# A change to a kernel

A Trainium2 kernel in Tile. Each change is traced through the code before it is run; then its result is given, and at the end why.

## The reference

~~~python
import numpy as np
import jax
import jax.numpy as jnp
def _softmax(x, axis=-1):
    return jax.nn.softmax(x, axis=axis)
def _gelu(x):
    return jax.nn.gelu(x, approximate=True)
def _silu(x):
    return jax.nn.silu(x)
def _sigmoid(x):
    return jax.nn.sigmoid(x)
def _layernorm(x, axis=-1, eps=1e-05):
    m = jnp.mean(x, axis=axis, keepdims=True)
    v = jnp.var(x, axis=axis, keepdims=True)
    return (x - m) / jnp.sqrt(v + eps)
def _scatter_add(tgt, idx, src, axis=0):
    return tgt.at[idx].add(src)
def _segment_sum(src, seg, n):
    return jax.ops.segment_sum(src, seg, n)
kernel_name = 'mk_macaron_d1_jaxref_r8_19b785'
def setup_inputs(seed: int=0):
    np.random.seed(seed)
    _w = jnp.asarray
    def _L0_attn_setup():
        import jax, jax.numpy as jnp
        from jax import lax
        import numpy as np
        D_MODEL, D_INNER, D_STATE, D_CONV, DT_RANK = (128, 256, 16, 4, 64)
        B, L = (2, 128)
        key = jax.random.key(seed)
        ks = jax.random.split(key, 10)
        s = lambda *sh: 1.0 / np.sqrt(sh[0])
        return {'x': jax.random.normal(ks[0], (B, L, D_MODEL), jnp.float32), 'W_in': jax.random.normal(ks[1], (D_MODEL, 2 * D_INNER), jnp.float32) * s(D_MODEL), 'conv_w': jax.random.normal(ks[2], (D_INNER, D_CONV), jnp.float32) * s(D_CONV), 'conv_b': jax.random.normal(ks[3], (D_INNER,), jnp.float32) * 0.1, 'W_x': jax.random.normal(ks[4], (D_INNER, DT_RANK + 2 * D_STATE), jnp.float32) * s(D_INNER), 'W_dt': jax.random.normal(ks[5], (DT_RANK, D_INNER), jnp.float32) * s(DT_RANK), 'b_dt': jax.random.uniform(ks[6], (D_INNER,), jnp.float32, -4.0, -2.0), 'A_log': jnp.log(jnp.broadcast_to(jnp.arange(1, D_STATE + 1, dtype=jnp.float32), (D_INNER, D_STATE))), 'D_param': jnp.ones((D_INNER,), jnp.float32), 'W_out': jax.random.normal(ks[7], (D_INNER, D_MODEL), jnp.float32) * s(D_INNER)}
    _L0_attn_in = _L0_attn_setup()
    def _L0_ffn_setup():
        import jax, jax.numpy as jnp
        import numpy as np
        B, S, H = (2, 128, 128)
        E, F = (8, 512)
        GATE_TEMP = 0.1
        key = jax.random.key(seed)
        ks = jax.random.split(key, 6)
        s_h = 1.0 / np.sqrt(H)
        s_f = 1.0 / np.sqrt(F)
        return {'hidden_states': jax.random.normal(ks[0], (B, S, H), dtype=jnp.float32), 'w_router': jax.random.normal(ks[1], (H, E), dtype=jnp.float32) * s_h, 'w_gating': jax.random.normal(ks[2], (H, E), dtype=jnp.float32) * s_h, 'w_gate': jax.random.normal(ks[3], (E, H, F), dtype=jnp.float32) * s_h, 'w_up': jax.random.normal(ks[4], (E, H, F), dtype=jnp.float32) * s_h, 'w_down': jax.random.normal(ks[5], (E, F, H), dtype=jnp.float32) * s_f}
    _L0_ffn_in = _L0_ffn_setup()
    _d = {'L0_attn_x': _L0_attn_in['x'], 'L0_attn_W_in': _L0_attn_in['W_in'], 'L0_attn_conv_w': _L0_attn_in['conv_w'], 'L0_attn_conv_b': _L0_attn_in['conv_b'], 'L0_attn_W_x': _L0_attn_in['W_x'], 'L0_attn_W_dt': _L0_attn_in['W_dt'], 'L0_attn_b_dt': _L0_attn_in['b_dt'], 'L0_attn_A_log': _L0_attn_in['A_log'], 'L0_attn_D_param': _L0_attn_in['D_param'], 'L0_attn_W_out': _L0_attn_in['W_out'], 'L0_ffn_w_router': _L0_ffn_in['w_router'], 'L0_ffn_w_gating': _L0_ffn_in['w_gating'], 'L0_ffn_w_gate': _L0_ffn_in['w_gate'], 'L0_ffn_w_up': _L0_ffn_in['w_up'], 'L0_ffn_w_down': _L0_ffn_in['w_down']}
    _x0 = _d['L0_attn_x']
    _d['L0_attn_x'] = jax.random.normal(jax.random.fold_in(jax.random.key(seed), 1), (4, 1024, 128), dtype=_x0.dtype)
    del _x0
    return _d
def reference(L0_attn_x, L0_attn_W_in, L0_attn_conv_w, L0_attn_conv_b, L0_attn_W_x, L0_attn_W_dt, L0_attn_b_dt, L0_attn_A_log, L0_attn_D_param, L0_attn_W_out, L0_ffn_w_router, L0_ffn_w_gating, L0_ffn_w_gate, L0_ffn_w_up, L0_ffn_w_down):
    def _L0_attn_ref(x, W_in, conv_w, conv_b, W_x, W_dt, b_dt, A_log, D_param, W_out):
        import jax, jax.numpy as jnp
        from jax import lax
        import numpy as np
        D_MODEL, D_INNER, D_STATE, D_CONV, DT_RANK = (128, 256, 16, 4, 64)
        B, L = (2, 128)
        b, l, _ = x.shape
        d_inner, d_conv = conv_w.shape
        dt_rank = W_dt.shape[0]
        d_state = A_log.shape[1]
        xz = x @ W_in
        xs, z = jnp.split(xz, 2, axis=-1)
        xp = jnp.pad(xs, ((0, 0), (d_conv - 1, 0), (0, 0))).transpose(0, 2, 1)
        xc = lax.conv_general_dilated(xp, conv_w[:, None, :], (1,), 'VALID', feature_group_count=d_inner, dimension_numbers=('NCH', 'OIH', 'NCH'))
        xc = jax.nn.silu(xc.transpose(0, 2, 1) + conv_b)
        dbl = xc @ W_x
        dt = jax.nn.softplus(dbl[..., :dt_rank] @ W_dt + b_dt)
        Bm = dbl[..., dt_rank:dt_rank + d_state]
        Cm = dbl[..., dt_rank + d_state:]
        A = -jnp.exp(A_log)
        dA = jnp.exp(dt[..., None] * A)
        dBx = (dt * xc)[..., None] * Bm[:, :, None, :]
        def step(h, inp):
            dA_t, dBx_t, C_t = inp
            h = dA_t * h + dBx_t
            y = jnp.einsum('bdn,bn->bd', h, C_t)
            return (h, y)
        h0 = jnp.zeros((b, d_inner, d_state), x.dtype)
        _, ys = lax.scan(step, h0, (dA.transpose(1, 0, 2, 3), dBx.transpose(1, 0, 2, 3), Cm.transpose(1, 0, 2)))
        y = ys.transpose(1, 0, 2) + xc * D_param
        y = y * jax.nn.silu(z)
        return y @ W_out
    def _L0_ffn_ref(hidden_states, w_router, w_gating, w_gate, w_up, w_down):
        import jax, jax.numpy as jnp
        import numpy as np
        B, S, H = (2, 128, 128)
        E, F = (8, 512)
        GATE_TEMP = 0.1
        x = hidden_states
        router_probs = jax.nn.softmax(jnp.einsum('bsh,he->bse', x, w_router), axis=-1)
        gate_weights = jax.nn.softmax(jnp.einsum('bsh,he->bse', x, w_gating) / GATE_TEMP, axis=-1)
        g = jnp.einsum('bsh,ehf->ebsf', x, w_gate)
        u = jnp.einsum('bsh,ehf->ebsf', x, w_up)
        h = jax.nn.silu(g) * u
        expert_out = jnp.einsum('ebsf,efh->ebsh', h, w_down)
        cw = router_probs * gate_weights
        cw = cw / (jnp.sum(cw, axis=-1, keepdims=True) + 1e-09)
        out = jnp.einsum('ebsh,bse->bsh', expert_out, cw)
        return out
    x = L0_attn_x
    x = x + 0.5 * _L0_ffn_ref(_layernorm(x, axis=-1), L0_ffn_w_router, L0_ffn_w_gating, L0_ffn_w_gate, L0_ffn_w_up, L0_ffn_w_down)
    x = x + _L0_attn_ref(_layernorm(x, axis=-1), L0_attn_W_in, L0_attn_conv_w, L0_attn_conv_b, L0_attn_W_x, L0_attn_W_dt, L0_attn_b_dt, L0_attn_A_log, L0_attn_D_param, L0_attn_W_out)
    x = x + 0.5 * _L0_ffn_ref(_layernorm(x, axis=-1), L0_ffn_w_router, L0_ffn_w_gating, L0_ffn_w_gate, L0_ffn_w_up, L0_ffn_w_down)
    return x
_drawn_inputs = setup_inputs
def setup_inputs(seed=0):
    import zlib
    import numpy as np
    out = dict(_drawn_inputs(seed))
    spreads = {'L0_attn_D_param': (1.0, 0.2)}
    factors = {}
    for name, (base, spread) in spreads.items():
        noise = np.random.default_rng([zlib.crc32(name.encode()), seed]).standard_normal(out[name].shape)
        drawn = base * np.exp(spread * noise) if base else spread * noise
        out[name] = jnp.asarray(drawn.astype(out[name].dtype))
    for name, factor in factors.items():
        out[name] = (out[name] * factor).astype(out[name].dtype)
    return out
~~~

## The kernel

This version passes the check below.

~~~python
from contextlib import ExitStack
import concourse.bass as bass
import concourse.tile as tile
from concourse import mybir
from concourse.masks import make_identity
from concourse._compat import with_exitstack
F32 = mybir.dt.float32
F32R = mybir.dt.float32r
AF = mybir.ActivationFunctionType
ALU = mybir.AluOpType
AX = mybir.AxisListType
ET = mybir.EngineType
PSUM = bass.MemoryType.PSUM
DRAM = bass.MemoryType.DRAM
LAG = 8
HB = 10
LAG = 8
HB = 10
BIG = 10
TMP = 3
TOL = 0.4
START = (80, 152, 256, 352, 456, 552, 656, 752)
N0 = 36
SPR = 1.56
EPI = 130
XP = 23
BU = -4
TIGHT = (-22, -19, -15, -13)
LOOSE = (-47, -38, -32, -29)
WIDE = (0, 24, 24, 24, 24, 24, 24, 24)
EARLY = (0, 3, 3, 3, 3, 3, 1, 3)
LATE = (7, 15, 15, 15, 15, 15, 15, 15)
NA = 1
TA = 3
AP = 19
CWT = 10
XS = 9
SP = 28
CV = 8
TAPS = (0, 2, 8, 10)
DF = 35
GT = 4
PO = 10
POW = 4
WL = 2
WS = 3
SPL2 = 115
CWT0 = 11
FENDS = {0: 12, 1: 13, 9: 13, 15: 12}
OUT = 3
SL = 0.5
CAP = 5.1
class Plan:
    def __init__(self):
        self.pe = self.act = self.dve = self.pool = 0.0
        self.table = None
        self.hi, self.lo = [], []
        self.reader = None
        self.locks = []
        self.spare = []
    def on_pe(self, cost, after=0.0):
        self.pe = max(self.pe, after) + cost
        return self.pe + 0.1
    def on_act(self, cost, after=0.0, table=None):
        self.act = max(self.act, after)
        if table and table != self.table:
            self.act += 1.29
            self.table = table
        self.act += cost
        return self.act + 0.1
    def on_pool(self, cost, after):
        self.pool = max(self.pool, after)
        self.locks.append((self.pool, self.pool + cost))
        self.pool += cost
        return self.pool + 0.1
    def unlocked(self, t):
        for a, b in self.locks[-12:]:
            if a <= t < b:
                return b
        return t
    def act_put(self, fn, cost, ready, first=False):
        it = [fn, cost, ready, False, None]
        self.spare.insert(0 if first else len(self.spare), it)
        return it
    def act_fill(self, limit):
        while self.spare and max(self.act, self.spare[0][2]) + self.spare[0][1] <= limit:
            self.act_run()
    def act_run(self):
        it = self.spare.pop(0)
        it[3], it[4] = True, self.on_act(it[1], it[2])
        it[0]()
    def act_need(self, it):
        while not it[3]:
            self.act_run()
        return it[4]
    def put(self, fn, cost, ready=0.0, low=False):
        it = [fn, cost, max(ready, 0.0), False]
        (self.lo if low else self.hi).append(it)
        return it
    def run(self, it):
        q = self.hi if it in self.hi else self.lo
        q.remove(it)
        it[3] = True
        self.dve = max(self.dve, it[2])
        if it[1] == 1.21:
            self.dve = self.unlocked(self.dve)
            self.pool = max(self.pool, self.dve + it[1])
        self.dve += it[1]
        it.append(self.dve + 0.1)
        it[0]()
    def pick(self):
        for it in self.hi:
            if it[2] <= self.dve:
                return it
        if self.lo and self.lo[0][2] <= self.dve:
            return self.lo[0]
        c = self.hi + self.lo[:1]
        return min(c, key=lambda it: it[2]) if c else None
    def fill(self, limit):
        while True:
            it = self.pick()
            if it is None or max(self.dve, it[2]) >= limit:
                return
            self.run(it)
    def need(self, done):
        while not done():
            assert self.hi or self.lo
            self.run(self.hi[0] if self.hi else self.lo[0])
    def need_lo(self, left):
        while len(self.lo) > left:
            self.run(self.lo[0])
    def now(self, fn, cost, ready, slack):
        self.fill(ready - slack)
        self.dve = max(self.dve, ready) + cost
        fn()
        return self.dve + 0.1
@with_exitstack
def tile_macaron_mamba_moe(
    ctx: ExitStack,
    tc: tile.TileContext,
    x_in: bass.AP,
    W_in: bass.AP,
    conv_w: bass.AP,
    conv_b: bass.AP,
    W_x: bass.AP,
    W_dt: bass.AP,
    b_dt: bass.AP,
    A_log: bass.AP,
    D_param: bass.AP,
    W_out: bass.AP,
    w_router: bass.AP,
    w_gating: bass.AP,
    w_gate: bass.AP,
    w_up: bass.AP,
    w_down: bass.AP,
    out: bass.AP,
):
    nc = tc.nc
    V, G, S, T = nc.vector, nc.gpsimd, nc.scalar, nc.tensor
    NB, L, H = x_in.shape
    E, _, F = w_gate.shape
    DI = conv_w.shape[0]
    NS = A_log.shape[1]
    R = W_dt.shape[0]
    TB = 512
    J = TB // 128
    NBLK = NB * L // TB
    BPB = L // TB
    FC = F // 128
    ND = DI // 128
    NE2 = 2 * E
    P = 128
    xf = x_in.rearrange("b l h -> (b l) h")
    of = out.rearrange("b l h -> (b l) h")
    const = ctx.enter_context(tc.tile_pool(name="const", bufs=1))
    sb = ctx.enter_context(tc.tile_pool(name="sb", bufs=1))
    ps = ctx.enter_context(tc.tile_pool(name="ps", bufs=1, space=PSUM))
    dr = ctx.enter_context(tc.tile_pool(name="dr", bufs=2, space=DRAM))
    plan = Plan()
    def big(name):
        return sb.tile([P, 2, TB], F32, tag="big", bufs=BIG, name=name)
    def misc(name):
        plan.need(lambda: plan.reader is None or plan.reader[3])
        return ps.tile([P, TB], F32, tag="misc", bufs=1, name=name)
    assert NBLK == 8
    order = [(1, 0), (1, 1), (1, 2), (1, 3), (2, 0), (1, 4), (2, 1), (1, 5), (2, 2), (1, 6), (1, 7)]
    order += [(2, k) for k in range(3, NBLK)]
    xt, fed, mixed = {}, set(), set()
    def load_x(k):
        t = sb.tile([P, J, H], F32, tag="x", bufs=6, name=f"x_{k}")
        nc.sync.dma_start(
            out=t, in_=xf[k * TB : (k + 1) * TB, :].rearrange("(j p) h -> p j h", p=P)
        )
        xt[k] = t
    load_x(0)
    ident = const.tile([P, P], F32, name="ident")
    make_identity(nc, ident)
    nhalf = const.tile([P, J], F32, name="nhalf")
    V.memset(nhalf, -0.5)
    eps5 = const.tile([P, J], F32, name="eps5")
    eps9 = const.tile([P, J], F32, name="eps9")
    minus = const.tile([P, J], F32, name="minus")
    V.memset(eps5, 1e-5)
    V.memset(eps9, 1e-9)
    V.memset(minus, -1.0)
    wrg = sb.tile([P, P], F32, tag="tmp", bufs=TMP, name="wrg")
    V.memset(wrg, 0.0)
    nc.sync.dma_start(out=wrg[:, 0:E], in_=w_router)
    nc.sync.dma_start(out=wrg[:, E:NE2], in_=w_gating)
    wrg_h = const.tile([P, P], F32R, name="wrg_h")
    wrg_l = const.tile([P, P], F32R, name="wrg_l")
    V.tensor_copy(wrg_h, wrg)
    V.tensor_tensor(wrg_l, wrg, wrg_h.bitcast(F32), ALU.subtract)
    wh, wl, wd, raws = {}, {}, {}, {}
    def load_expert(e):
        tag, bufs = (("xc", 1), ("y", 2))[e % 3 > 0]
        raw = sb.tile([P, 2, F], F32, tag=tag, bufs=bufs, name=f"wraw_{e}")
        nc.sync.dma_start(out=raw[:, 0, :], in_=w_gate[e])
        nc.sync.dma_start(out=raw[:, 1, :], in_=w_up[e])
        wd[e] = const.tile([P, FC * H], F32, name=f"wd_{e}")
        nc.sync.dma_start(
            out=wd[e].rearrange("p (c h) -> p c h", c=FC),
            in_=w_down[e].rearrange("(c p) h -> p c h", p=P),
        )
        wh[e] = const.tile([P, 2, F], F32R, name=f"wh_{e}")
        wl[e] = const.tile([P, 2, F], F32R, name=f"wl_{e}")
        raws[e] = raw
    def split_expert(e):
        raw = raws.pop(e)
        if e == 0:
            V.tensor_copy(wh[e], raw)
            V.tensor_tensor(wl[e], raw, wh[e].bitcast(F32), ALU.subtract)
        else:
            S.copy(wh[e], raw)
            G.tensor_tensor(wl[e], raw, wh[e].bitcast(F32), ALU.subtract)
    w_in_sb = const.tile([P, 2 * DI], F32, name="w_in_sb")
    w_x_sb = const.tile([P, ND, R + 2 * NS], F32, name="w_x_sb")
    w_dt_sb = const.tile([R, DI], F32, name="w_dt_sb")
    w_out_sb = const.tile([P, ND, H], F32, name="w_out_sb")
    cw_sb = const.tile([P, ND, 4], F32, name="cw_sb")
    cb_sb = const.tile([P, ND], F32, name="cb_sb")
    bdt_sb = const.tile([P, ND], F32, name="bdt_sb")
    A_sb = const.tile([P, ND, NS], F32, name="A_sb")
    D_sb = const.tile([P, ND], F32, name="D_sb")
    st_sb = const.tile([P, ND, NS], F32, name="st_sb")
    def load_mamba():
        nc.sync.dma_start(out=w_in_sb, in_=W_in)
        nc.sync.dma_start(out=w_x_sb, in_=W_x.rearrange("(d p) n -> p d n", p=P))
        nc.sync.dma_start(out=w_dt_sb, in_=W_dt)
        nc.sync.dma_start(out=w_out_sb, in_=W_out.rearrange("(d p) n -> p d n", p=P))
        nc.sync.dma_start(out=cw_sb, in_=conv_w.rearrange("(d p) n -> p d n", p=P))
        nc.sync.dma_start(out=A_sb, in_=A_log.rearrange("(d p) n -> p d n", p=P))
        for t, a in ((cb_sb, conv_b), (bdt_sb, b_dt), (D_sb, D_param)):
            nc.sync.dma_start(out=t, in_=a.rearrange("(d p) -> p d", p=P))
    def norm_stats(src, name, d):
        st = sb.tile([P, J, 6], F32, tag="st", bufs=2, name=f"st_{name}")
        mv = sb.tile([P, J, 2], F32, tag="mv", bufs=2, name=f"mv_{name}")
        rs = sb.tile([P, J], F32, tag="rs", bufs=2, name=f"rs_{name}")
        for j in range(J):
            V.bn_stats(st[:, j, :], src[:, j, :])
        for j in range(J):
            V.bn_aggr(mv[:, j, :], st[:, j, :])
        nb = sb.tile([P, J], F32, tag="nb", bufs=2, name=f"nb_{name}")
        G.tensor_tensor(rs, mv[:, :, 1], eps5, ALU.add)
        G.tensor_tensor(rs, rs, nhalf, ALU.pow)
        G.tensor_tensor(nb, mv[:, :, 0], rs, ALU.mult)
        G.tensor_tensor(nb, nb, minus, ALU.mult)
        d["rs"], d["nb"], d["nb_at"] = rs, nb, plan.on_pool(2.2, plan.dve)
    def normalize(src, rs, nb, name, at):
        xn = sb.tile([P, J, H], F32, tag="xn", bufs=2, name=f"xn_{name}")
        for j in range(J):
            S.activation(
                xn[:, j, :], src[:, j, :], AF.Identity,
                bias=nb[:, j : j + 1], scale=rs[:, j : j + 1],
            )
        return xn, plan.on_act(0.385 * J, at)
    def transposed(xn, name, after):
        pt = misc(f"pt_{name}")
        for j in range(J):
            T.transpose(pt[:, j * P : (j + 1) * P], xn[:, j, :], ident)
        return pt, plan.on_pe(0.11 * J, after)
    ffn = {}
    silu_at, h_at = {}, {}
    def ffn_events(s):
        kind, k = order[s]
        d = ffn[s] = {}
        nm = f"f{kind}_{k}"
        def ln():
            plan.need(lambda: kind == 1 or k in mixed)
            plan.put(lambda: norm_stats(xt[k], nm, d), 1.15)
        def nrm():
            plan.need(lambda: "nb" in d)
            d["xn"], d["xn_at"] = normalize(xt[k], d["rs"], d["nb"], nm, d["nb_at"])
        def tr():
            pt, at = transposed(d["xn"], nm, d["xn_at"])
            xh = d["xh"] = sb.tile([P, TB], F32R, tag="xh", bufs=2, name=f"xh_{nm}")
            xl = sb.tile([P, TB], F32R, tag="xl", bufs=2, name=f"xl_{nm}")
            S.copy(xh, pt)
            def low():
                V.tensor_tensor(xl, pt, xh.bitcast(F32), ALU.subtract)
                d["xl"] = xl
            plan.reader = d["low"] = plan.put(low, 0.6, plan.on_act(0.6, at))
        def logits():
            plan.need(lambda: "xl" in d)
            xh, xl = d["xh"], d["xl"]
            lt = misc(f"lt_{nm}")
            T.matmul(lt, wrg_h, xh, start=True, stop=False)
            T.matmul(lt, wrg_h, xl, start=False, stop=False)
            T.matmul(lt, wrg_l, xh, start=False, stop=True)
            ls = d["ls"] = sb.tile([NE2, TB], F32, tag="tmp", bufs=TMP, name=f"ls_{nm}")
            S.copy(ls, lt[0:NE2, :])
            d["ls_at"] = plan.on_act(0.65, plan.on_pe(0.7, d["low"][4]))
        def logits2():
            ls = d["ls"]
            lg = misc(f"lg_{nm}")
            for j in range(J):
                T.transpose(
                    lg[:, j * NE2 : (j + 1) * NE2], ls[:, j * P : (j + 1) * P], ident[0:NE2, 0:NE2]
                )
            lv = lg[:, 0 : J * NE2].rearrange("p (j s e) -> p j s e", j=J, s=2)
            mx = sb.tile([P, J, 2], F32, tag="mx", bufs=2, name=f"mx_{nm}")
            ex = sb.tile([P, J, 2, E], F32, tag="ex", bufs=2, name=f"ex_{nm}")
            def shift():
                V.tensor_reduce(mx, lv, AX.X, ALU.max)
                V.tensor_tensor(
                    ex, lv, mx.unsqueeze(3).to_broadcast([P, J, 2, E]), ALU.subtract
                )
                d["ex"] = ex
            plan.reader = plan.put(shift, 0.3, plan.on_pe(0.3, d["ls_at"]))
        def burst():
            if "exp" in d:
                return
            plan.need(lambda: "ex" in d)
            ex = d["ex"]
            S.activation(ex[:, :, 0, :], ex[:, :, 0, :], AF.Exp)
            S.activation(ex[:, :, 1, :], ex[:, :, 1, :], AF.Exp, scale=10.0)
            d["exp"] = ex
            plan.put(cw1, 0.25, plan.on_act(0.3, 0.0, "exp"))
        def cw1():
            ex = d["exp"]
            sm = sb.tile([P, J, 2], F32, tag="sm", bufs=2, name=f"sm_{nm}")
            c = sb.tile([P, J, E], F32, tag="cw", bufs=2, name=f"cw_{nm}")
            cs = sb.tile([P, J], F32, tag="cs", bufs=2, name=f"cs_{nm}")
            V.tensor_reduce(sm, ex, AX.X, ALU.add)
            pr = sb.tile([P, J], F32, tag="pr", bufs=2, name=f"pr_{nm}")
            G.tensor_tensor(c, ex[:, :, 0, :], ex[:, :, 1, :], ALU.mult)
            G.tensor_tensor(pr, sm[:, :, 0], sm[:, :, 1], ALU.mult)
            G.tensor_tensor(pr, pr, eps9, ALU.mult)
            def cw2():
                V.tensor_reduce(cs, c, AX.X, ALU.add)
                G.tensor_tensor(cs, cs, pr, ALU.add)
                G.tensor_tensor(cs, cs, cs, ALU.add)
                plan.put(cw3, 0.2, plan.on_pool(0.6, plan.dve + 0.1))
            def cw3():
                V.reciprocal(cs, cs)
                G.tensor_tensor(c, c, cs.unsqueeze(2).to_broadcast([P, J, E]), ALU.mult)
                d["cw"] = c
                d["cw_at"] = plan.on_pool(0.4, plan.dve + 0.1)
            plan.put(cw2, 0.25, plan.on_pool(1.0, plan.dve + 0.1))
        def cwt():
            plan.need(lambda: "cw" in d)
            pt = misc(f"cwt_{nm}")
            for j in range(J):
                T.transpose(pt[0:E, j * P : (j + 1) * P], d["cw"][:, j, :], ident)
            ct = sb.tile([E, TB], F32, tag="tmp", bufs=TMP, name=f"ct_{nm}")
            S.copy(ct, pt[0:E, :])
            plan.on_act(0.62, plan.on_pe(0.44, d["cw_at"]))
            cd = d["cd"] = dr.tile([E, TB], F32, tag="cd", bufs=2, name=f"cd_{nm}")
            nc.sync.dma_start(out=cd, in_=ct)
            for e in range(2):
                load_cw(s, e)
        if s == 0:
            return [(0, ln), (0, nrm), (0, tr), (1, logits), (3, logits2), (4, burst), (CWT0, cwt)]
        ln_at, nrm_at, tr_at, lg_at = TIGHT if s in (4, len(order) - 1) else LOOSE
        return [
            (ln_at, ln), (nrm_at, nrm), (tr_at, tr), (lg_at, logits), (lg_at + 2, logits2),
            (lg_at + 3, lambda: riders.append(burst)), (BU, burst), (CWT, cwt),
        ]
    def load_cw(s, e):
        d = ffn[s]
        kind, k = order[s]
        t = sb.tile([P, TB], F32, tag="cwb", bufs=3, name=f"cwb_{kind}_{k}_{e}")
        nc.sync.dma_start(out=t, in_=d["cd"][e, :].partition_broadcast(P))
        d["cwb", e] = t
    def split(s, e):
        return s * E + e >= SPL2
    def gu(s, c):
        d = ffn[s]
        kind, k = order[s]
        e, f = divmod(c, FC)
        assert e not in raws
        plan.need(lambda: "xl" in d)
        nm = f"{kind}_{k}_{c}"
        cols = slice(f * P, (f + 1) * P)
        pg = ps.tile([P, TB], F32, tag="pg", bufs=2, name=f"pg_{nm}")
        pu = ps.tile([P, TB], F32, tag="pu", bufs=2, name=f"pu_{nm}")
        if f == 2 and split(s, e):
            w = d["wds", e] = sb.tile([P, 2, FC * H], F32R, tag="big", bufs=BIG, name=f"wds_{s}_{e}")
            V.tensor_copy(w[:, 0, :], wd[e])
            V.tensor_tensor(w[:, 1, :], wd[e], w[:, 0, :].bitcast(F32), ALU.subtract)
        q = c % 2
        if q == 0:
            d["hp"] = sb.tile([P, 2, TB], F32, tag="h", bufs=HB // 2, name=f"h_{nm}")
        h = d["hp"]
        g = s * GPS * FC + c
        for i, o in ((0, pg), (1, pu)):
            T.matmul(o, wh[e][:, i, cols], d["xh"], start=True, stop=False)
            T.matmul(o, wh[e][:, i, cols], d["xl"], start=False, stop=False)
            T.matmul(o, wl[e][:, i, cols], d["xh"], start=False, stop=True)
        t = plan.on_pe(0.69, silu_at.get(g - 2, 0.0))
        plan.act_fill(t + TOL - (1.29 if plan.table != "silu" else 0.0))
        if f == FC - 1:
            for w in list(ffn.values()):
                if "take" in w:
                    plan.act_need(w["take"])
        S.activation(h[:, q, :], pg, AF.Silu)
        t = plan.on_act(0.55, t, "silu")
        silu_at[g] = t
        t = max(t, plan.on_pe(0.69, h_at.get(g - 2, 0.0)))
        def mul():
            V.tensor_tensor(h[:, q, :], h[:, q, :], pu, ALU.mult)
        h_at[g] = d["h_at", c] = plan.now(mul, 0.62, t, SL)
        if q == 1:
            if split(s, e):
                hh = sb.tile([P, 2, TB], F32R, tag="h", bufs=HB // 2, name=f"hh_{nm}")
                hl = sb.tile([P, 2, TB], F32R, tag="big", bufs=BIG, name=f"hl_{nm}")
                V.tensor_copy(hh, h)
                V.tensor_tensor(hl, h, hh.bitcast(F32), ALU.subtract)
                plan.dve += 1.9
                d["h_at", c - 1] = d["h_at", c] = plan.dve + 0.1
                d["h", c - 1] = hh[:, 0, :], hl[:, 0, :]
                d["h", c] = hh[:, 1, :], hl[:, 1, :]
            else:
                d["h", c - 1] = (h[:, 0, :],)
                d["h", c] = (h[:, 1, :],)
    def down(s, c):
        d = ffn[s]
        kind, k = order[s]
        e, f = divmod(c, FC)
        if f == 0:
            for o in list(ffn.values()):
                if "take" in o:
                    plan.act_need(o["take"])
                plan.need(lambda: not o.get("tmp") or o["tmp"][3])
            d["pd"] = ps.tile([P, TB], F32, tag="pd", bufs=1, name=f"pd_{kind}_{k}_{e}")
            if e + 2 < E:
                load_cw(s, e + 2)
        h = d.pop(("h", c))
        if len(h) == 2:
            w = d["wds", e][:, :, f * H : (f + 1) * H]
            T.matmul(d["pd"], w[:, 0, :], h[0], start=(f == 0), stop=False)
            T.matmul(d["pd"], w[:, 0, :], h[1], start=False, stop=False)
            T.matmul(d["pd"], w[:, 1, :], h[0], start=False, stop=(f == FC - 1))
            t = plan.on_pe(0.69, d["h_at", c])
        else:
            T.matmul(d["pd"], wd[e][:, f * H : (f + 1) * H], h[0], start=(f == 0), stop=(f == FC - 1))
            t = plan.on_pe(0.86, d["h_at", c])
        if f < FC - 1:
            return
        cwb = d.pop(("cwb", e))
        pd = d["pd"]
        edge = s in (0, len(order) - 1)
        def weigh():
            if e == 0:
                d["acc"] = sb.tile([P, TB], F32, tag="acc", bufs=2, name=f"acc_{kind}_{k}")
                V.tensor_tensor(d["acc"], pd, cwb, ALU.mult)
            else:
                tmp = sb.tile([P, TB], F32, tag="tmp", bufs=TMP, name=f"tmp_{kind}_{k}_{e}")
                V.tensor_tensor(tmp, pd, cwb, ALU.mult)
                V.tensor_tensor(d["acc"], d["acc"], tmp, ALU.add)
                plan.dve += 0.6
        def take():
            if e == 0:
                acc = d["acc"] = sb.tile([P, TB], F32, tag="acc", bufs=2, name=f"acc_{kind}_{k}")
                S.copy(acc, pd)
                d["sum"] = pool_put(lambda: G.tensor_tensor(acc, acc, cwb, ALU.mult), 1.25, plan.act)
            else:
                acc = d["acc"]
                tmp = sb.tile([P, TB], F32, tag="tmp", bufs=TMP, name=f"tmp_{kind}_{k}_{e}")
                S.copy(tmp, pd)
                pool_put(lambda: G.tensor_tensor(tmp, tmp, cwb, ALU.mult), 1.25, plan.act)
                d["sum"] = pool_put(lambda: G.tensor_tensor(acc, acc, tmp, ALU.add), 1.25, plan.act)
            if e == E - 1:
                pool_run(None)
        if edge:
            d["tmp"] = plan.put(weigh, 0.6, t)
        else:
            d["take"] = plan.act_put(take, 0.58, t, True)
    def ffn_end(s):
        kind, k = order[s]
        d = ffn.pop(s)
        if "take" in d:
            plan.act_need(d["take"])
        plan.need(lambda: not d.get("tmp") or d["tmp"][3])
        at = pool_need(d["sum"]) if "sum" in d else d["tmp"][4]
        pt = misc(f"fo_{kind}_{k}")
        for j in range(J):
            T.transpose(pt[:, j * P : (j + 1) * P], d["acc"][:, j * P : (j + 1) * P], ident)
        x = xt[k]
        def upd():
            V.tensor_tensor(x, x, pt.rearrange("p (j h) -> p j h", j=J), ALU.add)
            fed.add(k)
            if kind == 2:
                nc.sync.dma_start(
                    out=of[k * TB : (k + 1) * TB, :].rearrange("(j p) h -> p j h", p=P), in_=x
                )
        plan.reader = plan.put(upd, 0.6, plan.on_pe(0.44, at))
    carry = {}
    busy = set()
    for k in range(NBLK):
        for q in range(NS // 2):
            busy.add(START[k] + (WIDE[k]) + N0 + 8 * int(SPR * q))
    stored = {}
    ahead = {"next": 0, "free": 3}
    def pump():
        while ahead["free"] and ahead["next"] < NBLK * NS and ahead["next"] // NS in stored:
            k, n = divmod(ahead["next"], NS)
            t = sb.tile([P, 2, TB], F32, tag="bcb", bufs=3, name=f"bcb_m{k}_{n}")
            nc.sync.dma_start(out=t, in_=stored[k]["bc"][:, n, :].partition_broadcast(P))
            stored[k]["bcb", n] = t
            ahead["next"] += 1
            ahead["free"] -= 1
    riders = []
    pend = []
    def pool_put(fn, cost, ready):
        it = [fn, cost, ready, False, None]
        pend.append(it)
        if not plan.lo:
            pool_run(None)
        return it
    def pool_run(after):
        total = 0.0
        while pend and (after is None or total + pend[0][1] < CAP):
            it = pend.pop(0)
            total += it[1]
            ins = it[0]()
            it[3], it[4] = True, plan.on_pool(it[1], max(it[2], plan.dve))
            if after is not None:
                tc.add_manual_dep(
                    ins.ins, after.ins.name, mybir.DependencyInfo(mybir.DependencyClass.Sync, mybir.DependencyReason.DATA),
                    reason="shared SBUF port",
                )
    def pool_need(it):
        if not it[3]:
            pool_run(None)
        return it[4]
    def mamba_events(k):
        d = {}
        nm = f"m{k}"
        first = k % BPB == 0
        last = k % BPB == BPB - 1
        def ln():
            plan.need(lambda: k in fed)
            plan.put(lambda: norm_stats(xt[k], nm, d), 1.15)
        def nrm():
            plan.need(lambda: "nb" in d)
            d["xn"], d["xn_at"] = normalize(xt[k], d["rs"], d["nb"], nm, d["nb_at"])
        def tr():
            pt, at = transposed(d["xn"], nm, d["xn_at"])
            d["xT"] = sb.tile([P, TB], F32, tag="xT", bufs=2, name=f"xT_{nm}")
            S.copy(d["xT"], pt)
            d["xT_at"] = plan.on_act(0.69, at)
        def inproj():
            xs = sb.tile([P, ND, TB + 3], F32, tag="xs", bufs=1, name=f"xs_{nm}")
            if first:
                G.memset(xs[:, :, 0:3], 0.0)
            else:
                G.tensor_copy(xs[:, :, 0:3], carry["halo"])
            d["xs"] = xs
        def xsproj(i):
            xs = d["xs"]
            d["xsp"] = i + 1
            pi = misc(f"xs{i}_{nm}")
            T.matmul(pi, w_in_sb[:, i * P : (i + 1) * P], d["xT"], start=True, stop=True)
            S.copy(xs[:, i, 3:], pi)
            plan.on_act(0.69, plan.on_pe(0.86, d["xT_at"]))
            if i == ND - 1 and not last:
                carry["halo"] = sb.tile([P, ND, 3], F32, tag="halo", bufs=1, name=f"halo_{nm}")
                G.tensor_copy(carry["halo"], xs[:, :, TB : TB + 3])
        def conv(i):
            if i == 0:
                d["cv"] = big(f"cv_{nm}")
            cv, xs = d["cv"], d["xs"]
            assert d["xsp"] > i
            S.activation(
                cv[:, i, :], xs[:, i, 0:TB], AF.Identity,
                bias=cb_sb[:, i : i + 1], scale=cw_sb[:, i, 0:1],
            )
            t = plan.on_act(0.61)
            if True:
                def tap(q):
                    V.scalar_tensor_tensor(
                        cv[:, i, :], xs[:, i, q : q + TB], cw_sb[:, i, q : q + 1], cv[:, i, :],
                        ALU.mult, ALU.add,
                    )
                    if q < 3:
                        d["tap"] = plan.put(lambda: tap(q + 1), 0.67)
                    else:
                        d["conv"] = d.get("conv", 0) + 1
                        d["cv_at"] = plan.dve + 0.1
                plan.put(lambda: tap(1), 0.67, t)
        def conv_taps(q):
            xs = d["xs"]
            a = big(f"tap{q}_{nm}")
            def one(i):
                if q == 0:
                    S.activation(
                        a[:, i, :], xs[:, i, 0:TB], AF.Identity,
                        bias=cb_sb[:, i : i + 1], scale=cw_sb[:, i, 0:1],
                    )
                else:
                    S.activation(a[:, i, :], xs[:, i, q : q + TB], AF.Copy, scale=cw_sb[:, i, q : q + 1])
                if i == ND - 1 and q:
                    d["cv_it"] = pool_put(lambda: G.tensor_tensor(d["cv"], d["cv"], a, ALU.add), 2.4, plan.act)
            if q == 0:
                d["cv"] = a
            for i in range(ND):
                d["tap_it"] = plan.act_put(lambda i=i: one(i), 0.61, 0.0)
        def act():
            if fast:
                plan.need(lambda: d.get("conv") == ND)
                at = d["cv_at"]
            else:
                plan.act_need(d["tap_it"])
                at = pool_need(d["cv_it"])
            xc = d["xc"] = sb.tile([P, ND, TB], F32, tag="xc", bufs=1, name=f"xc_{nm}")
            S.activation(xc, d["cv"], AF.Silu)
            d["xc_at"] = plan.on_act(1.05, at, "silu")
        def xproj():
            pb = misc(f"dbl_{nm}")
            for i in range(ND):
                T.matmul(pb[0 : R + 2 * NS, :], w_x_sb[:, i, :], d["xc"][:, i, :], start=(i == 0), stop=(i == ND - 1))
            db = sb.tile([R + 2 * NS, TB], F32, tag="dbl", bufs=1, name=f"db_{nm}")
            S.copy(db, pb[0 : R + 2 * NS, :])
            d["db_at"] = plan.on_act(1.55, plan.on_pe(1.72, d["xc_at"]))
            bc = d["bc"] = dr.tile([2, NS, TB], F32, tag="bc", bufs=2, name=f"bc_{nm}")
            nc.sync.dma_start(out=bc.rearrange("a n t -> (a n) t"), in_=db[R : R + 2 * NS, :])
            d["db"] = db
            stored[k] = d
            pump()
        def dtproj(i):
            pv = misc(f"v{i}_{nm}")
            T.matmul(pv, w_dt_sb[:, i * P : (i + 1) * P], d["db"][0:R, :], start=True, stop=True)
            if i == 0:
                d["dt"] = big(f"dt_{nm}")
            S.activation(d["dt"][:, i, :], pv, AF.Identity, bias=bdt_sb[:, i : i + 1])
            d["dtp"] = i + 1
            plan.on_act(0.9, plan.on_pe(1.04, d["db_at"]))
        def softplus():
            S.activation(d["dt"], d["dt"], AF.Softplus)
            d["spt"] = plan.on_act(1.08, 0.0, "softplus")
        def dtfin():
            dx = d["dx"] = big(f"dx_{nm}")
            d["dx_it"] = plan.put(lambda: V.tensor_tensor(dx, d["dt"], d["xc"], ALU.mult), 1.14, d["spt"]) if fast else pool_put(lambda: G.tensor_tensor(dx, d["dt"], d["xc"], ALU.mult), 2.4, d["spt"])
            y = d["y"] = sb.tile([P, ND, TB], F32, tag="y", bufs=2, name=f"y_{nm}")
            for i in range(ND):
                d["y_it"] = plan.act_put(
                    lambda i=i: S.activation(y[:, i, :], d["xc"][:, i, :], AF.Copy, scale=D_sb[:, i : i + 1]), 0.61, 0.0
                )
        def exps(n):
            plan.need_lo(4 * OUT)
            da = d["da", n] = big(f"da_{nm}_{n}")
            for i in range(ND):
                S.activation(da[:, i, :], d["dt"][:, i, :], AF.Exp, scale=A_sb[:, i, n : n + 1])
            t = plan.on_act(1.22, 0.0, "exp")
            if n == 0:
                if fast:
                    plan.need(lambda: d["dx_it"][3])
                else:
                    t = max(t, pool_need(d["dx_it"]))
            for f, cost in ((prod, 1.21), (lambda n: step(n, 0), 1.2), (lambda n: step(n, 1), 1.2), (read, 1.2)):
                plan.put(lambda f=f: f(n), cost, t, low=True)
        def prod(n):
            bcb = d["bcb", n]
            hb = d["hb"] = ps.tile([P, ND, TB], F32, tag="hb", bufs=1, name=f"hb_{nm}_{n}")
            mul = V.tensor_tensor(hb, d["dx"], bcb[:, 0:1, :].to_broadcast([P, ND, TB]), ALU.mult)
            pool_run(mul)
        def step(n, i):
            hb = d["hb"]
            V.tensor_tensor_scan(
                hb[:, i, :], d["da", n][:, i, :], hb[:, i, :],
                0.0 if first else st_sb[:, i, n : n + 1], ALU.mult, ALU.add,
            )
        def read(n):
            hb = d.pop("hb")
            da = d.pop(("da", n))
            bcb = d.pop(("bcb", n))
            if not last:
                V.tensor_copy(st_sb[:, :, n : n + 1], hb[:, :, TB - 1 : TB])
            V.tensor_tensor(da, hb, bcb[:, 1:2, :].to_broadcast([P, ND, TB]), ALU.mult)
            ahead["free"] += 1
            pump()
            plan.act_need(d["y_it"])
            it = pool_put(lambda: G.tensor_tensor(d["y"], d["y"], da, ALU.add), 2.4, plan.dve)
            if n == NS - 1:
                d["scanned"] = it
        def zproj(i):
                if i == 0:
                    d["zs"] = big(f"zs_{nm}")
                zs = d["zs"]
                d["zp"] = i + 1
                pz = misc(f"z{i}_{nm}")
                T.matmul(pz, w_in_sb[:, DI + i * P : DI + (i + 1) * P], d["xT"], start=True, stop=True)
                S.activation(zs[:, i, :], pz, AF.Silu)
                plan.on_act(0.55, plan.on_pe(0.86), "silu")
        def gate():
            assert d["zp"] == ND
            d["yg"] = d.pop("zs")
            plan.need(lambda: "scanned" in d)
            if quick:
                def mul():
                    V.tensor_tensor(d["yg"], d["yg"], d["y"], ALU.mult)
                at = pool_need(d["scanned"])
                d["gated"] = plan.put(mul, 1.14, at)
                return
            d["gated"] = pool_put(lambda: G.tensor_tensor(d["yg"], d["yg"], d["y"], ALU.mult), 2.4, plan.dve)
        def outproj():
            if quick:
                plan.need(lambda: d["gated"][3])
                at = d["gated"][4]
            else:
                at = pool_need(d["gated"])
            po = misc(f"po_{nm}")
            for j in range(J):
                for i in range(ND):
                    T.matmul(
                        po[:, j * P : (j + 1) * P], d["yg"][:, i, j * P : (j + 1) * P],
                        w_out_sb[:, i, :], start=(i == 0), stop=(i == ND - 1),
                    )
            x = xt[k]
            def upd():
                V.tensor_tensor(x, x, po.rearrange("p (j h) -> p j h", j=J), ALU.add)
                mixed.add(k)
            plan.reader = plan.put(upd, 0.6, plan.on_pe(1.8, at))
        w = WIDE[k]
        fast = k == 0
        quick = k in (0, NBLK - 1)
        def free_slot(t):
            while START[k] + t in busy:
                t += 8
            return t
        v = w + LATE[k]
        e = EARLY[k]
        ev = [
            (-1 - 2 * e, ln), (NA - e, nrm), (TA, tr), (XS, inproj), (XS, lambda: xsproj(0)), (XS + 2, lambda: xsproj(1)),
            (AP + w, act), (XP + w, xproj),
            (XP + w + 2, lambda: dtproj(0)), (XP + w + 4, lambda: dtproj(1)), (free_slot(SP + w), softplus), (DF + w, dtfin),
        ]
        if fast:
            ev = [(XS + CV, lambda: conv(0)), (XS + CV + 2, lambda: conv(1))] + ev
        else:
            ev = [(XS + CV + t, lambda q=q: conv_taps(q)) for q, t in enumerate(TAPS)] + ev
        for q in range(NS // 2):
            t = N0 + 8 * int(SPR * q) + w
            def two(q=q):
                while riders:
                    riders.pop(0)()
                exps(2 * q)
                exps(2 * q + 1)
            ev += [(t, two)]
        ev += [
            (EPI + v, lambda: zproj(0)), (EPI + v + 2, lambda: zproj(1)), (EPI + v + GT, gate), (EPI + v + PO + (0 if quick else POW), outproj),
        ]
        return ev
    events = {}
    def add(base, evs):
        for t, f in evs:
            events.setdefault(max(0, base + t), []).append(f)
    GPS = E
    add(0, [(0, lambda: load_expert(0)), (0, lambda: split_expert(0))])
    for s in range(len(order)):
        add(8 * GPS * s, ffn_events(s))
        kind, k = order[s]
        if kind == 1 and k + 1 < NBLK:
            add(8 * GPS * s, [(8, lambda k=k: load_x(k + 1))])
        add(8 * GPS * (s + 1), [(FENDS.get(s, 20), lambda s=s: ffn_end(s))])
    for k in range(NBLK):
        add(START[k], mamba_events(k))
    for e in range(1, E):
        add(8 * (e - 1), [(WL, lambda e=e: load_expert(e)), (WS, lambda e=e: split_expert(e))])
    add(8 * E, [(0, load_mamba)])
    def a_neg():
        S.activation(A_sb, A_sb, AF.Exp)
        V.tensor_scalar(A_sb, A_sb, -1.0, None, ALU.mult)
    add(8 * E, [(12, a_neg)])
    S.preload_act_table_set("natural_log_exp_and_others")
    nst = len(order) * GPS * FC
    total = nst + LAG
    done = 0
    with tc.manual_schedule(engines={ET.PE, ET.Activation, ET.DVE, ET.Pool, ET.SP}):
        grp = 0
        while events or done < nst:
            for q in range(FC):
                for f in events.pop(8 * grp + q, []):
                    f()
                c = grp * FC + q
                if c < nst:
                    gu(c // (GPS * FC), c % (GPS * FC))
            for q in range(FC):
                for f in events.pop(8 * grp + 4 + q, []):
                    f()
                if q == FC - 1:
                    bound = (grp + 2) * FC - LAG
                else:
                    bound = min(done + 1, (grp + 2) * FC - LAG)
                while done < min(nst, bound):
                    down(done // (GPS * FC), done % (GPS * FC))
                    done += 1
            grp += 1
            if done >= nst and not events:
                plan.need(lambda: not plan.hi and not plan.lo)
_INS = [
    "L0_attn_x", "L0_attn_W_in", "L0_attn_conv_w", "L0_attn_conv_b", "L0_attn_W_x",
    "L0_attn_W_dt", "L0_attn_b_dt", "L0_attn_A_log", "L0_attn_D_param", "L0_attn_W_out",
    "L0_ffn_w_router", "L0_ffn_w_gating", "L0_ffn_w_gate", "L0_ffn_w_up", "L0_ffn_w_down",
]
_OUTS = [((4, 1024, 128), "float32")]
def kernel(**inputs):
    import numpy as _np
    import concourse.bacc as _bacc
    import concourse.tile as _tile
    from concourse import mybir as _mybir
    from concourse.bass_utils import run_bass_kernel_spmd as _run
    nc = _bacc.Bacc("TRN2", target_bir_lowering=False, num_devices=1, dynamic_dma_scratch_size=1024)
    arrays, args = {}, []
    for name in _INS:
        a = _np.ascontiguousarray(inputs[name])
        arrays[f"in_{name}_dram"] = a
        args.append(nc.dram_tensor(f"in_{name}_dram", a.shape, _mybir.dt.from_np(a.dtype), kind="ExternalInput").ap())
    for i, (shape, dtype) in enumerate(_OUTS):
        dt = _mybir.dt.from_np(_np.dtype(dtype))
        args.append(nc.dram_tensor(f"out_{i}_dram", shape, dt, kind="ExternalOutput").ap())
    with _tile.TileContext(nc, schedule_with_timeline_sim=True) as tc:
        tile_macaron_mamba_moe(tc, *args)
    r = _run(nc, [arrays], core_ids=[0])
    return r.results[0]["out_0_dram"]
~~~

## The check

Each version is built for the chip and then run in the instruction-level simulator with its race detector on. The run must end, and the outputs must be finite and agree with the reference within bounds. A version can fail by a data race, a semaphore race, a deadlock, NaN or inf, wrong values, a read of memory that it has not written, or a refusal by the build. The simulator fills memory that was never written with NaN and refuses most reads of bytes that still belong to an earlier tile. Tile gives a tile its slot at its first write; tiles of one tag take their slots in the order in which the code first writes them, while other ready work may be reordered; a deadlock over slots is found when the kernel is built.

## Change 1, to the kernel above

~~~diff
--- before.py
+++ after.py
@@ -37,7 +37,7 @@
 XS = 9
 SP = 28
 CV = 8
-TAPS = (0, 2, 8, 10)
+TAPS = (0, 1, 2, 3)
 DF = 35
 GT = 4
 PO = 10
@@ -49,7 +49,7 @@
 FENDS = {0: 12, 1: 13, 9: 13, 15: 12}
 OUT = 3
 SL = 0.5
-CAP = 5.1
+CAP = 5.8
 class Plan:
     def __init__(self):
         self.pe = self.act = self.dve = self.pool = 0.0
@@ -521,28 +521,30 @@
             ahead["next"] += 1
             ahead["free"] -= 1
     riders = []
-    pend = []
-    def pool_put(fn, cost, ready):
+    pend, credit = [], [0.0]
+    def pool_put(fn, cost, ready, first=False):
         it = [fn, cost, ready, False, None]
-        pend.append(it)
+        pend.insert(0 if first else len(pend), it)
         if not plan.lo:
             pool_run(None)
         return it
     def pool_run(after):
-        total = 0.0
-        while pend and (after is None or total + pend[0][1] < CAP):
-            it = pend.pop(0)
-            total += it[1]
-            ins = it[0]()
-            it[3], it[4] = True, plan.on_pool(it[1], max(it[2], plan.dve))
-            if after is not None:
-                tc.add_manual_dep(
-                    ins.ins, after.ins.name, mybir.DependencyInfo(mybir.DependencyClass.Sync, mybir.DependencyReason.DATA),
-                    reason="shared SBUF port",
-                )
+        credit[0] = min(credit[0] + CAP, CAP)
+        while pend and (after is None or credit[0] > 0.0):
+            pool_one(after)
+    def pool_one(after):
+        it = pend.pop(0)
+        credit[0] -= it[1]
+        ins = it[0]()
+        it[3], it[4] = True, plan.on_pool(it[1], max(it[2], plan.dve))
+        if after is not None:
+            tc.add_manual_dep(
+                ins.ins, after.ins.name, mybir.DependencyInfo(mybir.DependencyClass.Sync, mybir.DependencyReason.DATA),
+                reason="shared SBUF port",
+            )
     def pool_need(it):
-        if not it[3]:
-            pool_run(None)
+        while not it[3]:
+            pool_one(None)
         return it[4]
     def mamba_events(k):
         d = {}
@@ -611,7 +613,7 @@
                 else:
                     S.activation(a[:, i, :], xs[:, i, q : q + TB], AF.Copy, scale=cw_sb[:, i, q : q + 1])
                 if i == ND - 1 and q:
-                    d["cv_it"] = pool_put(lambda: G.tensor_tensor(d["cv"], d["cv"], a, ALU.add), 2.4, plan.act)
+                    d["cv_it"] = pool_put(lambda: G.tensor_tensor(d["cv"], d["cv"], a, ALU.add), 2.4, plan.act, True)
             if q == 0:
                 d["cv"] = a
             for i in range(ND):
~~~

### Trace

1. The diff, hunk by hunk.
- `TAPS` goes from (0, 2, 8, 10) to (0, 1, 2, 3): the event times of `conv_taps(q)`, which names a `big` tile `a` and queues two ScalarE items in `plan.spare`.
- `CAP` goes from 5.1 to 5.8: the Pool budget per `prod`.
- `pool_put` gains `first` (insert at the head of `pend`). `pool_run` uses a carried `credit`. `pool_one` emits one item. `pool_need` emits items only up to the one needed. Touched: emission order of GpSimd ops on `cv`, `a`, `y`, `da`, `dx`, `yg` (tags `big`, `y`), `acc`, `tmp`, `cwb`.
- The conv add `cv += a` is put with `first=True`.

2. Tap times. For block 1, `START` is 152, `XS + CV` = 17, so taps fall at 169, 170, 171, 172. `xsproj(1)` is at 152 + 11 = 163, so `xs[:, :, 3:]` is written in code before any tap. The halo columns come from `inproj` at 161. Inputs are written in time.

3. Does `a` get written before its add? `one(i)` runs through `act_put` in FIFO order, and `pool_put` is called inside `one` at `i == ND - 1`, after both halves of `a`. `d["cv"] = a` of q = 0 is queued first, so both halves of `cv` are written before any add is put. Head insertion cannot move an add ahead of its own put.

4. Does `act` still see all three adds? It runs `plan.act_need(d["tap_it"])`, then `pool_need(d["cv_it"])`, then `S.activation(xc, d["cv"], AF.Silu)`. `d["cv_it"]` is the add of q = 3, the last one put. Before the change it sat behind adds 1 and 2, and `pool_need` drained all of `pend`. Now add 3 is inserted at index 0. If adds 1 and 2 are pending, `pend` is [add3, add2, add1, ...], and `while not it[3]: pool_one(None)` stops after add3. Worse, if a `prod` pops add3 within its credit, `it[3]` is already true and `pool_need` emits nothing. The Silu is then written before add1 or add2. Tile orders by access history, so that add becomes a later write after the Silu's read: no race, but `xc` lacks a tap. The open question is whether an add can still be pending at `act`.

5. Time of `act`: `AP + w` = 19 + 24 = 43, so event 195 for block 1, 23 event slots or about three groups after the last tap at 172. In each group PE is charged 4 × 1.38 + 4 × 0.86 ≈ 9 units. `pend` drains in full when `pool_put` finds `plan.lo` empty or at `take` with `e == E - 1`; otherwise each `prod` releases credit.

6. Is `plan.lo` busy then? Block 0's `two` events: 80 + 36 + 8 × int(1.56 q) gives offsets 0, 8, 24, 32, 48, 56, 72, 80, so times 116, 124, 140, 148, 164, 172, 188, 196. The pairs at 164, 172 and 188 fall in the window. Each pair puts 8 low items of about 1.2, so `plan.lo` is often non-empty and up to about four to six `prod` calls occur between 169 and 195. For block 2 (taps 273–276, `act` 299), block 1's pairs sit at 212 + offsets: 260, 268, 284, 292. The same overlap holds.

7. Credit by hand. On entry `credit = min(credit + 5.8, 5.8)`. With 2.4 items from 5.8: 3.4, 1.0, −1.4, so three items. The next call gives 4.4: 2.0, −0.4, two items. Then 5.4: three items. Thus one or two `prod` calls clear all three head adds once they have been put.

8. When are the adds put? The eight `one` items of 0.61 run only in `act_fill(t + TOL ...)` gaps, or under `act_need`. Each `gu` leaves ScalarE about 1.38 − 0.55 of gap, one item; the window holds roughly 13 `gu` calls, shared with `take` items (put first) and with `exps` plus table loads of 1.29. `act_need(w["take"])` pops from the head, where `take` sits, so it forces no taps. `read` calls `act_need(d["y_it"])`, already done for the earlier block. With eight items and such gaps, taps finish by about 180–190. Adds come two `gu` calls apart, while `prod` calls come one per 4.8 units of low DVE work plus the `mul` of every `gu`, so two adds may be pending together.

9. Case: add2 and add3 both pending, [add3, add2]. A `prod` pops add3 and continues while credit is positive. Credit on entry is at least 5.8 − 2.4 = 3.4 after a `pool_run`, so at least two 2.4 items leave: add3 and add2. But `pool_one(None)` under `pool_need` and `pool_run(None)` also subtract credit, with no floor. A drain of several items drives credit far below zero, for instance −10; the next `prod` then gives −4.2 and emits nothing, although it recovers 5.8 per call, and every `pool_put` with empty `plan.lo` adds 5.8 too. The fault needs no sufficient `prod` and no full drain between the last put and `act`. A full drain at `e == E - 1` lands near the stage boundary plus `LAG` (two groups): about 192 + 8..16, after 195 for block 1. For other blocks: `act` at 299, 395, 499, 595, 699, 795; boundaries 320, 384, 512, 576, 704, 768. Some are covered (595, 795 possibly 395), others rely on `prod` or on a `pool_put` that finds `plan.lo` empty. The exact float schedule over seven blocks cannot be run on paper. With `OUT = 3`, `need_lo(12)` at 188 leaves lows that run between 188 and 195, containing `prod` calls, which makes clearing likely if taps end by about 188.

10. Other `pool_need` users. `d["sum"]`, `d["scanned"]`, `d["gated"]` and `d["dx_it"]` are appended at the tail, so FIFO popping emits all earlier items of their chain first. `gated` is put after `scanned`, behind the last `y` add. Head insertion only delays them. These close.

11. Slots. Four `big` tap tiles now live sooner, beside `dt`, `dx` and up to about five `da` tiles of the earlier block: 4 + 2 + 5 = 11 against `BIG = 10` at worst. Under manual order a writer of a new tile waits on readers that must be emitted earlier or on a free engine. Head insertion frees `a` tiles fast but delays `y += da` and the `tmp` (3 slots) and `cwb` releases. A Pool add tied by `add_manual_dep` to a later `prod`, while an earlier ScalarE write waits for its slot, could close a cycle if that `prod` needs... `prod` reads `dx` and `bcb` only, but sits behind DVE `mul` ops waiting on Silu. A build-time deadlock is possible, not shown.

12. Manual deps name an already emitted `mul`, as before; operands are unchanged and legal.

13. Weighing. The concrete defect is step 4: the last-put add goes to the head and `pool_need` no longer drains. It bites only if an add is pending at `act`. The backlog (about 7.3 Pool units per `prod` interval against 5.8 credit, with unfloored debits) and ScalarE load from `exps` make late taps or starved credit plausible in at least one of seven blocks. A dropped tap gives finite wrong `xc`. A slot deadlock ranks second. The forecast is wrong values, by a narrow margin.

Verdict before the run: it gives wrong values (chance of passing: 40 in 100).

### Result

The version gave wrong values.

~~~text
output 0 (4, 1024, 128): relative error 1.476e-01 (under 2e-2 is asked for); farthest at (2, 459, 120): -1.3190467357635498 for -5.864970684051514
~~~

## Trying a fix

Step 4 found it. The farthest element (2, 459, 120) is row 2·1024 + 459 = 2507, in block 4, whose `act` at 499 step 9 left uncovered; 1.476e-01 fits missing taps. `act` must await every add, whatever their order; other `pool_need` items are appended.

~~~diff
--- before.py
+++ after.py
@@ -614,5 +614,5 @@
                     S.activation(a[:, i, :], xs[:, i, q : q + TB], AF.Copy, scale=cw_sb[:, i, q : q + 1])
                 if i == ND - 1 and q:
-                    d["cv_it"] = pool_put(lambda: G.tensor_tensor(d["cv"], d["cv"], a, ALU.add), 2.4, plan.act, True)
+                    d.setdefault("cv_its", []).append(pool_put(lambda: G.tensor_tensor(d["cv"], d["cv"], a, ALU.add), 2.4, plan.act, True))
             if q == 0:
                 d["cv"] = a
@@ -625,5 +625,5 @@
             else:
                 plan.act_need(d["tap_it"])
-                at = pool_need(d["cv_it"])
+                at = max([pool_need(it) for it in d["cv_its"]])
             xc = d["xc"] = sb.tile([P, ND, TB], F32, tag="xc", bufs=1, name=f"xc_{nm}")
             S.activation(xc, d["cv"], AF.Silu)
~~~

`act_need(d["tap_it"])` puts all three adds, and `act` then emits each one before the Silu, in whatever order they stand in `pend`. Head insertion, credit and the new `TAPS` stay. The adds share `cv`, so their order alters only rounding. Emitting them sooner shifts later Pool work, and with `BIG = 10` a slot deadlock could newly appear; the failing version was built with nearly the same order, so that risk is modest. Chance of passing: 83 in 100.

The patched version passed the check.

The run confirms that `act` needs all three adds emitted before its Silu, and that this patched order builds; no chip ran it. It does not show how many adds were late, or in which blocks other than block 4. The patch cures the fault: it adds only the waits that the data need, and gives up nothing of `TAPS`, `CAP`, credit or head insertion. The code shows no other `pool_put` with `first`.

## Why change 1 failed

The fault is in emission order, and the rule comes from the code: `pool_need(it)` covers a chain only if `it` is the last of that chain to leave `pend`. The kernel before the change was protected by tail appends and a full drain. A chip would be harmed too, since the program itself reads `cv` too early.

The trace in hindsight. Step 4 decided it. Step 9 says the drain lands at the boundary "plus `LAG` (two groups): about 192 + 8..16". `bound` reaches 4 × `grp` at the end of each group, a lag of one group and not two, so the last `down` falls at boundary + 7 and `take` is forced by + 11: 200 to 203, inside the range given. Its conclusion for 195 stands. Step 6 counts the pair at 164 in the window, but 164 lies before the first tap at 169; only low items left over from it can run there. Step 7's "one or two `prod` calls" holds only while no drain has taken the credit far below zero, the case that step 9 then gives. Step 8's "about 180–190", step 9's "clearing likely" and step 13's 7.3 units were guesses. The failing run and the patched version's pass bear out that an add was still pending at some `act`. Step 11's slot deadlock occurred in neither version, though the patched version keeps the separate tap tiles.

To carry over. When a deferred-emission queue gains head insertion, or its wait stops draining the whole queue, check that every item of the chain that the reader needs is emitted before the reader. A wait on one item is enough where that item is the last of the chain to leave the queue; otherwise wait on each, as the patch does.
